# A change to a kernel

A Trainium2 kernel in raw Bass for eight cores. Each change is traced through the code before it is run; then its result is given, and at the end why.

## The inputs

From the reference program:

~~~python
kernel_name = 'mk_dlrm_tower_d1_rec_r8_9e8cac'
~~~

The reference program's inputs, by name, type and shape, before any split over the cores:

~~~text
dense_ctx: float32 [2048, 16]
ids: int32 [2048, 40]
tbl_0: float32 [12500, 32]
tbl_1: float32 [125000, 32]
tbl_2: float32 [12500, 32]
tbl_3: float32 [1250, 32]
tbl_4: float32 [125000, 32]
tbl_5: float32 [1250, 32]
tbl_6: float32 [1000, 32]
tbl_7: float32 [1250, 32]
tbl_8: float32 [1000, 32]
tbl_9: float32 [1250, 32]
tbl_10: float32 [1000, 32]
tbl_11: float32 [1000, 32]
tbl_12: float32 [1000, 32]
tbl_13: float32 [125000, 32]
tbl_14: float32 [125000, 32]
tbl_15: float32 [1000, 32]
tbl_16: float32 [12500, 32]
tbl_17: float32 [12500, 32]
tbl_18: float32 [1250, 32]
tbl_19: float32 [1000, 32]
tbl_20: float32 [12500, 32]
tbl_21: float32 [1000, 32]
tbl_22: float32 [1000, 32]
tbl_23: float32 [1000, 32]
tbl_24: float32 [125000, 32]
tbl_25: float32 [1000, 32]
tbl_26: float32 [12500, 32]
tbl_27: float32 [12500, 32]
tbl_28: float32 [125000, 32]
tbl_29: float32 [12500, 32]
tbl_30: float32 [12500, 32]
tbl_31: float32 [1000, 32]
tbl_32: float32 [1250, 32]
tbl_33: float32 [1000, 32]
tbl_34: float32 [12500, 32]
tbl_35: float32 [12500, 32]
tbl_36: float32 [1000, 32]
tbl_37: float32 [1000, 32]
tbl_38: float32 [12500, 32]
tbl_39: float32 [1000, 32]
W_top1: float32 [32, 512]
b_top1: float32 [512]
W_top2: float32 [512, 256]
b_top2: float32 [256]
W_top3: float32 [256, 1]
L0_rec_W: float32 [780, 32, 32]
L0_rec_dense_w: float32 [780, 16]
L0_rec_dense_b: float32 [16]
L0_rec_gamma: float32 [16]
L0_rec_beta: float32 [16]
~~~

## The kernel

This version passes the check below.

~~~python
from contextlib import ExitStack
import concourse.bass as bass
from concourse import mybir
F32 = mybir.dt.float32
F32R = mybir.dt.float32r
I32 = mybir.dt.int32
U16 = mybir.dt.uint16
ALU = mybir.AluOpType
ACT = mybir.ActivationFunctionType
CORES = 8
P = 128
BATCH = 2048
NB = BATCH // CORES
BT = NB // P
FIELDS = 40
E = 32
D = 16
LN_EPS = 0.001
HID1, HID2 = 512, 256
M1, M2 = HID1 // P, HID2 // P
CF = P // E
CHUNKS = FIELDS // CF
BATCHES = [(J, Is) for J in range(CHUNKS) for Is in [(I, I + 1) if I < J else (I,) for I in range(0, J + 1, 2)]]
OPS = [(J, [(r, I) for r in rs for I in Is if CF * I + r < CF * J + CF - 1]) for J, Is in BATCHES for rs in ((0, 1), (2, 3))]
NO, N_BATCH = len(OPS), len(BATCHES)
FIRST_BATCH = [min(b for b in range(N_BATCH) if BATCHES[b][0] == J) for J in range(CHUNKS)]
UNIT0 = [sum(len(us) for _, us in OPS[:o]) for o in range(NO)]
NU = sum(len(us) for _, us in OPS)
W_BLOCK0 = [J * (J + 1) // 2 for J in range(CHUNKS + 1)]
T_RING, PROD_RING, RED_LAG = 3, 6, 2
def tile_of(o, n):
    return (n + len(OPS[o - 1][1]) * (o % 2)) % CF
TILE_UNITS = [[UNIT0[o] + n for o in range(NO) for n in range(len(OPS[o][1])) if tile_of(o, n) == tile]
              for tile in range(CF)]
FIELDS_1000 = [6, 8, 10, 11, 12, 15, 19, 21, 22, 23, 25, 31, 33, 36, 37, 39]
FIELDS_1250 = [3, 5, 7, 9, 18, 32]
GATHER_FIELDS = [f for f in range(FIELDS) if f not in FIELDS_1000 + FIELDS_1250]
HOT_CHUNKS = (0, 2, 3, 6, 8, 9)
HOT_K = {0: 8, 2: 8, 3: 8, 6: 8, 8: 10, 9: 10}
HOT_N = {0: 4, 2: 4, 3: 4, 6: 4, 8: 4, 9: 2}
ONES = [(J, k) for J in HOT_CHUNKS for k in range(HOT_K[J])]
ONES_RING = 12
DVE_HOT = (0, 2)
ACT_HOT = (3, 6, 8, 9)
ROW_BLOCKS = 10
GATHER_CHUNKS = (1, 4, 5, 7, 9)
GATHER_C0 = {1: 0, 4: 0, 5: 0, 7: 0, 9: 2}
ORDER = (FIELDS_1000[0:4] + GATHER_FIELDS[0:4] + FIELDS_1000[4:12] + GATHER_FIELDS[4:12] + FIELDS_1000[12:16]
         + GATHER_FIELDS[12:16] + FIELDS_1250 + GATHER_FIELDS[16:18])
TBL0 = {J: sum(HOT_N[i] * HOT_K[i] for i in HOT_CHUNKS if i < J) for J in HOT_CHUNKS}
TBL_BLOCKS = sum(HOT_N[i] * HOT_K[i] for i in HOT_CHUNKS)
W_CHUNKS = [0, 3, 5, 7, 8, CHUNKS]
W_PARTS = [(W_BLOCK0[a], W_BLOCK0[b]) for a, b in zip(W_CHUNKS, W_CHUNKS[1:])]
DW_CHUNKS = [0, 4, 6, 8, CHUNKS]
DW_PARTS = [(UNIT0[2 * FIRST_BATCH[a]], UNIT0[2 * FIRST_BATCH[b]] if b < CHUNKS else NU)
            for a, b in zip(DW_CHUNKS, DW_CHUNKS[1:])]
LOADS = [
    ('idx', 0), ('row_no', 0), ('ids', 0), ('ids', 3), ('table', 0), ('ident', 0), ('w', 0), ('ids', 2), ('table', 2),
    ('dw', 0), ('table', 3), ('w', 1), ('ids', 6), ('w', 2), ('dw', 1), ('table', 6), ('ids', 8), ('w', 3), ('table', 8),
    ('dw', 2), ('ids', 9), ('table', 9), ('w', 4), ('const', 0), ('dw', 3),
]
_PAIRS = [('ones', q) for q, (J, k) in enumerate(ONES) if J in ACT_HOT and k % 2 == 0]
ACT_STEPS = (_PAIRS[0:2] + [('copy', 0), ('copy', 1)] + _PAIRS[2:3] + [('copy', 2)] + _PAIRS[3:4] + [('copy', 3)]
             + _PAIRS[4:5] + [('copy', 4)] + _PAIRS[5:7] + [('copy', 5)] + _PAIRS[7:8] + [('copy', 6)]
             + _PAIRS[8:11] + [('copy', 7)] + _PAIRS[11:13] + [('copy', 8)] + _PAIRS[13:18] + [('copy', 9)])
PE_AFTER = {FIRST_BATCH[J] - 1: J for J in range(1, CHUNKS)}
WARM_START, WARM_NORM = 34, 3
ADD_BEFORE = 1
def dlrm_tower(nc, dram, y_out):
    with ExitStack() as stack:
        def sb(name, shape, dt=F32):
            return stack.enter_context(nc.sbuf_tensor(name, shape, dt))
        def psum(name, shape):
            return stack.enter_context(nc.psum_tensor(name, shape, F32))
        def sem(name):
            return stack.enter_context(nc.semaphore(name))
        t_ps = psum("t_ps", [P, T_RING, 2, 2, NB])
        h_ps = psum("h_ps", [P, 512])
        plain_ps = psum("plain_ps", [P, 2, NB])
        w = sb("w", [P, W_BLOCK0[CHUNKS], P])
        dw = sb("dw", [P, NU * D])
        idx = sb("idx", [P, len(GATHER_FIELDS) * BT], I32)
        x_rows = sb("x_rows", [P, len(GATHER_CHUNKS), BT, P])
        hot_ids = sb("hot_ids", [P, len(HOT_CHUNKS), CF * NB], U16)
        row_no = sb("row_no", [P, 2, ROW_BLOCKS])
        hot_tbl = sb("hot_tbl", [P, TBL_BLOCKS, E])
        hot_ones = sb("hot_ones", [P, ONES_RING, CF, NB])
        one = sb("one", [P, 1])
        x_cols = sb("x_cols", [P, CHUNKS, NB])
        prod = sb("prod", [P, PROD_RING, CF, NB])
        ident = sb("ident", [P, P])
        warm = sb("warm", [P, NB], F32R)
        h_sb = sb("h_sb", [P, NB])
        sel_sb = sb("sel_sb", [P, D])
        sel_t = sb("sel_t", [D, P])
        centre = sb("centre", [D, D])
        sel_c = sb("sel_c", [P, D])
        stats = sb("stats", [P, BT, 6])
        mv = sb("mv", [P, BT, 2])
        eps = sb("eps", [P, 1])
        std = sb("std", [P, BT])
        inv = sb("inv", [P, BT])
        no_use = sb("no_use", [P, 1])
        scaled = sb("scaled", [D, NB])
        normed = sb("normed", [D, NB])
        gamma_sb = sb("gamma_sb", [D, 1])
        beta_sb = sb("beta_sb", [D, 1])
        cat_t = sb("cat_t", [2 * D, NB])
        a1 = sb("a1", [P, M1, NB])
        a2 = sb("a2", [P, M2, NB])
        y_sb = sb("y_sb", [1, NB])
        w1_sb = sb("w1_sb", [2 * D, HID1])
        b1_sb = sb("b1_sb", [P, M1])
        w2_sb = sb("w2_sb", [P, M1, HID2])
        b2_sb = sb("b2_sb", [P, M2])
        w3_sb = sb("w3_sb", [P, M2])
        s_ids = sem("s_ids")
        s_ident_in = sem("s_ident_in")
        s_dw = [sem(f"s_dw{n}") for n in range(len(DW_PARTS))]
        s_const = sem("s_const")
        s_row_no = sem("s_row_no")
        s_hot_ids = {J: sem(f"s_hot_ids{J}") for J in HOT_CHUNKS}
        s_hot_tbl = {J: sem(f"s_hot_tbl{J}") for J in HOT_CHUNKS}
        s_ones_dve = sem("s_ones_dve")
        s_ones_act = sem("s_ones_act")
        s_far = sem("s_far")
        s_one = sem("s_one")
        s_picked = sem("s_picked")
        s_w = [sem(f"s_w{n}") for n in range(len(W_PARTS))]
        s_x = {J: sem(f"s_x{J}") for J in GATHER_CHUNKS}
        s_warm = sem("s_warm")
        s_plain = sem("s_plain")
        s_cols = sem("s_cols")
        s_t = sem("s_t")
        s_prod = sem("s_prod")
        s_red = sem("s_red")
        s_ones = sem("s_ones")
        s_h = sem("s_h")
        s_z = sem("s_z")
        s_eps = sem("s_eps")
        s_stats = sem("s_stats")
        s_var = sem("s_var")
        s_inv = sem("s_inv")
        s_beta = sem("s_beta")
        s_centre = sem("s_centre")
        s_sel_c = sem("s_sel_c")
        s_centred = sem("s_centred")
        s_scaled = sem("s_scaled")
        s_inv_cols = sem("s_inv_cols")
        s_normed = sem("s_normed")
        s_std = sem("s_std")
        s_h1 = sem("s_h1")
        s_a1 = sem("s_a1")
        s_h2 = sem("s_h2")
        s_a2 = sem("s_a2")
        s_yps = sem("s_yps")
        s_y = sem("s_y")
        s_out = sem("s_out")
        CONSTS = [(sel_sb[:], "sel"), (sel_t[:], "sel_t"), (centre[:], "centre"), (gamma_sb[:], "gamma"),
                  (beta_sb[:], "beta"), (cat_t[D:2 * D, :], "ctx_in"), (w1_sb[:], "w1"), (b1_sb[:], "b1"), (w2_sb[:], "w2"),
                  (b2_sb[:], "b2"), (w3_sb[:], "w3")]
        N_CONST = len(CONSTS)
        GATHERED = {J: 16 * BT * (CF - GATHER_C0[J]) for J in GATHER_CHUNKS}
        def slots_of(o):
            n = len(OPS[o][1])
            if len(BATCHES[o // 2][1]) == 1:
                return t_ps[:, o % T_RING, 0:n, 0, :]
            return t_ps[:, o % T_RING].rearrange("p n s b -> p (n s) b")[:, 0:n, :]
        t_banks = t_ps[:].rearrange("p o n s b -> p (o n) (s b)")
        z_ps = plain_ps[:, 0, 0:BT * D].rearrange("p (t d) -> p t d", d=D)
        sel_c_ps = plain_ps[:, 1, 0:D]
        centred_ps = t_banks[0:D, 0, 0:NB]
        inv_ps = t_banks[0:D, 1, 0:NB]
        h1_ps = [t_banks[:, 2 + m, 0:NB] for m in range(M1)]
        h2_ps = [[t_banks[:, 0, 0:P], t_banks[:, 1, 0:P]], [h_ps[:, 0:P], plain_ps[:, 0, 0:P]]]
        y_ps = [t_banks[0:1, 2, 0:P], t_banks[0:1, 3, 0:P]]
        block = stack.enter_context(nc.Block())
        @block.sync
        def _(sp):
            for step, n in LOADS:
                if step == 'ids':
                    h, cols = HOT_CHUNKS.index(n), HOT_N[n] * NB
                    sp.dma_start(hot_ids[:, h, 0:cols],
                                 dram["hot_ids"][h:h + 1, 0:cols].to_broadcast([P, cols])).then_inc(s_hot_ids[n], 16)
                elif step == 'row_no':
                    sp.dma_start(row_no[:].rearrange("p s k -> p (s k)"), dram["row_no"]).then_inc(s_row_no, 16)
                elif step == 'ident':
                    sp.dma_start(ident[:, :], dram["ident"]).then_inc(s_ident_in, 16)
                elif step == 'idx':
                    sp.dma_start(idx[:, :], dram["ids_in"]).then_inc(s_ids, 16)
                elif step == 'table':
                    b0, b1 = TBL0[n], TBL0[n] + HOT_N[n] * HOT_K[n]
                    sp.dma_start(hot_tbl[:, b0:b1, :].rearrange("p b e -> p (b e)"),
                                 dram["hot_tables"][:, b0 * E:b1 * E]).then_inc(s_hot_tbl[n], 16)
                elif step == 'w':
                    g0, g1 = W_PARTS[n]
                    sp.dma_start(w[:, g0:g1, :].rearrange("p g c -> p (g c)"), dram["w"][:, g0 * P:g1 * P]).then_inc(s_w[n], 16)
                elif step == 'dw':
                    cols = slice(DW_PARTS[n][0] * D, DW_PARTS[n][1] * D)
                    sp.dma_start(dw[:, cols], dram["dw"][:, cols]).then_inc(s_dw[n], 16)
                else:
                    for dst, src in CONSTS:
                        sp.dma_start(dst, dram[src]).then_inc(s_const, 16)
            sp.wait_ge(s_y, BT)
            sp.dma_start(y_out, y_sb[:, :]).then_inc(s_out, 16)
            sp.wait_ge(s_out, 16)
        @block.gpsimd
        def _(pool):
            pool.wait_ge(s_ids, 16)
            at = -1
            for n, J in enumerate(GATHER_CHUNKS):
                for t in range(BT):
                    for c in range(GATHER_C0[J], CF):
                        at += 1
                        pool.indirect_dma_start(
                            x_rows[:, n, t, E * c:E * c + E], None, dram[f"tbl_{ORDER[CF * J + c]}"],
                            bass.IndirectOffsetOnAxis(ap=idx[:, at:at + 1], axis=0),
                        ).then_inc(s_x[J], 16)
        @block.scalar
        def _(act):
            def copy_y(t):
                act.wait_ge(s_yps, t + 1)
                nc.scalar.activation(y_sb[:, t * P:t * P + P], y_ps[t], ACT.Copy).then_inc(s_y, 1)
            act.wait_ge(s_row_no, 16)
            act.wait_ge(s_one, 1)
            pairs = 0
            for step, n in ACT_STEPS:
                if step == 'copy':
                    if n in GATHER_CHUNKS:
                        act.wait_ge(s_plain, sum(J in GATHER_CHUNKS for J in range(n + 1)))
                    else:
                        act.wait_ge(s_picked, ONES.index((n, HOT_K[n] - 1)) + 1)
                    nc.scalar.activation(x_cols[:, n, :], plain_ps[:, 0, :], ACT.Copy).then_inc(s_cols, 1)
                    continue
                J, k0 = ONES[n]
                cols = HOT_N[J] * NB
                if k0 == 0:
                    act.wait_ge(s_hot_ids[J], 16)
                slot = n % ONES_RING
                act.wait_ge(s_picked, n + 2 - ONES_RING)
                for k in (k0, k0 + 1):
                    last = nc.scalar.activation(hot_ones[:, slot + k - k0].rearrange("p c b -> p (c b)")[:, 0:cols],
                                                hot_ids[:, HOT_CHUNKS.index(J), 0:cols], ACT.Abs, bias=row_no[:, 1, k:k + 1])
                last.then_inc(s_far, 1)
                pairs += 1
                act.wait_ge(s_far, pairs)
                both = hot_ones[:, slot:slot + 2].rearrange("p s c b -> p s (c b)")[:, :, 0:cols]
                nc.scalar.activation(both, both, ACT.Relu, bias=one[:, 0:1], scale=-1.0).then_inc(s_ones_act, 1)
            act.wait_ge(s_const, 16 * N_CONST)
            act.wait_ge(s_eps, 1)
            nc.scalar.activation(no_use[:, :], eps[:, :], ACT.Sqrt)
            nc.scalar.activation(cat_t[0:D, :], beta_sb[:, :].to_broadcast([D, NB]), ACT.Copy).then_inc(s_beta, 1)
            act.wait_ge(s_centre, 1)
            nc.scalar.activation(sel_c[:, :], sel_c_ps, ACT.Copy).then_inc(s_sel_c, 1)
            act.wait_ge(s_red, NO)
            nc.scalar.activation(h_sb[:, :], h_ps[:, 0:NB], ACT.Copy).then_inc(s_h, 1)
            act.wait_ge(s_var, 1)
            nc.scalar.activation(std[:, :], mv[:, :, 1], ACT.Sqrt, bias=eps[:, :]).then_inc(s_std, 1)
            for m in range(M1):
                act.wait_ge(s_h1, m + 1)
                nc.scalar.activation(a1[:, m, :], h1_ps[m], ACT.Relu, bias=b1_sb[:, m:m + 1]).then_inc(s_a1, 1)
            for t in range(BT):
                rows = slice(t * P, t * P + P)
                for m in range(M2):
                    act.wait_ge(s_h2, M2 * t + m + 1)
                    nc.scalar.activation(a2[:, m, rows], h2_ps[t][m], ACT.Relu, bias=b2_sb[:, m:m + 1]).then_inc(s_a2, 1)
                if t:
                    copy_y(t - 1)
            copy_y(BT - 1)
        @block.vector
        def _(dve):
            nc.vector.memset(warm[:, :].bitcast(F32), 1.0).then_inc(s_warm, 1)
            nc.vector.memset(h_ps[:, 0:NB], 1.0).then_inc(s_ones, 1)
            nc.vector.memset(one[:, :], 1.0).then_inc(s_one, 1)
            nc.vector.memset(eps[:, :], LN_EPS).then_inc(s_eps, 1)
            dve.wait_ge(s_row_no, 16)
            for q, (J, k) in enumerate(ONES):
                if J not in DVE_HOT:
                    continue
                if k == 0:
                    dve.wait_ge(s_hot_ids[J], 16)
                if q >= ONES_RING:
                    dve.wait_ge(s_picked, q + 1 - ONES_RING)
                nc.vector.tensor_scalar(hot_ones[:, q % ONES_RING].rearrange("p c b -> p (c b)"),
                                        hot_ids[:, HOT_CHUNKS.index(J), :], row_no[:, 0, k:k + 1], None,
                                        ALU.is_equal).then_inc(s_ones_dve, 1)
            for o, (J, units) in enumerate(OPS):
                n = len(units)
                if o == 2 * FIRST_BATCH[J]:
                    dve.wait_ge(s_cols, J + 1)
                dve.wait_ge(s_t, o + 1)
                if o >= PROD_RING:
                    dve.wait_ge(s_red, o + 1 - PROD_RING)
                xj = x_cols[:, J, :].rearrange("p (u b) -> p u b", u=1).to_broadcast([P, n, NB])
                nc.vector.tensor_tensor(prod[:, o % PROD_RING, 0:n, :], slots_of(o), xj, ALU.mult).then_inc(s_prod, 1)
            dve.wait_ge(s_z, 1)
            for t in range(BT):
                last = nc.vector.bn_stats(stats[:, t, :], z_ps[:, t, :])
            last.then_inc(s_stats, 1)
            dve.wait_ge(s_stats, 1)
            for t in range(BT):
                last = nc.vector.bn_aggr(mv[:, t, :], stats[:, t, :])
            last.then_inc(s_var, 1)
            dve.wait_ge(s_const, 16 * N_CONST)
            dve.wait_ge(s_centred, 1)
            nc.vector.tensor_scalar(scaled[:, :], centred_ps, gamma_sb[:, 0:1], None, ALU.mult).then_inc(s_scaled, 1)
            dve.wait_ge(s_std, 1)
            nc.vector.reciprocal(inv[:, :], std[:, :]).then_inc(s_inv, 1)
            dve.wait_ge(s_scaled, 1)
            dve.wait_ge(s_inv_cols, 1)
            nc.vector.tensor_tensor(normed[:, :], inv_ps, scaled[:, :], ALU.mult).then_inc(s_normed, 1)
        @block.tensor
        def _(pe):
            def keep_up(n, spare):
                for _ in range(n):
                    nc.tensor.matmul(spare, warm[:, 0:P], warm[:, :], start=True, stop=True)
            def bring(J):
                if J:
                    pe.wait_ge(s_cols, J)
                if J in HOT_CHUNKS:
                    pe.wait_ge(s_hot_tbl[J], 16)
                    for k in range(HOT_K[J]):
                        q = ONES.index((J, k))
                        if J in DVE_HOT:
                            pe.wait_ge(s_ones_dve, sum(i in DVE_HOT for i, _ in ONES[:q + 1]))
                        elif k % 2 == 0:
                            pe.wait_ge(s_ones_act, sum(i in ACT_HOT for i, _ in ONES[:q + 2]) // 2)
                        for c in range(HOT_N[J]):
                            last = nc.tensor.matmul(plain_ps[E * c:E * c + E, 0, :], hot_tbl[:, TBL0[J] + c * HOT_K[J] + k, :],
                                                    hot_ones[:, q % ONES_RING, c, :], start=(k == 0),
                                                    stop=(k == HOT_K[J] - 1), tile_position=(0, E * c))
                        last.then_inc(s_picked, 1)
                if J in GATHER_CHUNKS:
                    if J == GATHER_CHUNKS[0]:
                        pe.wait_ge(s_ident_in, 16)
                    pe.wait_ge(s_x[J], GATHERED[J])
                    c0 = E * GATHER_C0[J]
                    for t in range(BT):
                        last = nc.tensor.matmul(plain_ps[c0:P, 0, t * P:t * P + P], x_rows[:, GATHER_CHUNKS.index(J), t, c0:P],
                                                ident[:, :], start=True, stop=True, tile_position=(0, c0))
                    last.then_inc(s_plain, 1)
            def interact(b):
                J, Is = BATCHES[b]
                pair = (2 * b, 2 * b + 1)
                for n, (first, _) in enumerate(W_PARTS):
                    if b == FIRST_BATCH[J] and W_BLOCK0[J] == first:
                        pe.wait_ge(s_w[n], 16)
                if J in Is:
                    pe.wait_ge(s_cols, J + 1)
                if pair[1] >= T_RING:
                    pe.wait_ge(s_prod, pair[1] + 1 - T_RING)
                for slot, I in enumerate(Is):
                    for o in pair:
                        mine = [r for r, of in OPS[o][1] if of == I]
                        for r in mine:
                            rows = slice(E * r, E * r + E)
                            last = nc.tensor.matmul(t_ps[:, o % T_RING, r % 2, slot, :], w[rows, W_BLOCK0[J] + I, :],
                                                    x_cols[rows, I, :], start=True, stop=True, tile_position=(E * r, 0))
                        if slot == len(Is) - 1:
                            last.then_inc(s_t, 1)
            def reduce(o):
                pe.wait_ge(s_prod, o + 1)
                if o == 0:
                    pe.wait_ge(s_ones, 1)
                for part, (first, _) in enumerate(DW_PARTS):
                    if UNIT0[o] == first:
                        pe.wait_ge(s_dw[part], 16)
                for n in range(len(OPS[o][1])):
                    u, tile = UNIT0[o] + n, tile_of(o, n)
                    last = nc.tensor.matmul(h_ps[E * tile:E * tile + D, 0:NB], dw[:, u * D:u * D + D],
                                            prod[:, o % PROD_RING, n, :], start=(u == TILE_UNITS[tile][0]),
                                            stop=(u == TILE_UNITS[tile][-1]), tile_position=(0, E * tile))
                last.then_inc(s_red, 1)
            pe.wait_ge(s_warm, 1)
            keep_up(WARM_START, plain_ps[:, 1, :])
            for b in range(N_BATCH):
                if b == 0:
                    bring(0)
                interact(b)
                if b in PE_AFTER:
                    bring(PE_AFTER[b])
                if b >= RED_LAG:
                    reduce(2 * (b - RED_LAG))
                    reduce(2 * (b - RED_LAG) + 1)
            pe.wait_ge(s_const, 16 * N_CONST)
            pe.wait_ge(s_cols, CHUNKS)
            nc.tensor.matmul(sel_c_ps, sel_t[:, :], centre[:, :], start=True, stop=True).then_inc(s_centre, 1)
            for o in range(2 * (N_BATCH - RED_LAG), NO):
                reduce(o)
            def output(t):
                for m in range(M2):
                    pe.wait_ge(s_a2, M2 * t + m + 1)
                    last = nc.tensor.matmul(y_ps[t], w3_sb[:, m:m + 1], a2[:, m, t * P:t * P + P],
                                            start=(m == 0), stop=(m == M2 - 1))
                last.then_inc(s_yps, 1)
            def add_inputs(m):
                nc.tensor.matmul(h1_ps[m], w1_sb[:, m * P:m * P + P], cat_t[:, :], start=True, stop=False)
            pe.wait_ge(s_beta, 1)
            for m in range(ADD_BEFORE):
                add_inputs(m)
            pe.wait_ge(s_sel_c, 1)
            pe.wait_ge(s_h, 1)
            for t in range(BT):
                last = nc.tensor.matmul(z_ps[:, t, :], h_sb[:, t * P:t * P + P], sel_sb[:, :], start=True, stop=True)
            last.then_inc(s_z, 1)
            nc.tensor.matmul(centred_ps, sel_c[:, :], h_sb[:, :], start=True, stop=True).then_inc(s_centred, 1)
            for m in range(ADD_BEFORE, M1):
                add_inputs(m)
            pe.wait_ge(s_inv, 1)
            for t in range(BT):
                last = nc.tensor.matmul(inv_ps[:, t * P:t * P + P], inv[:, t:t + 1].to_broadcast([P, D]), ident[:, :],
                                        start=True, stop=True)
            last.then_inc(s_inv_cols, 1)
            keep_up(WARM_NORM, h_ps[:, NB:2 * NB])
            pe.wait_ge(s_normed, 1)
            for m in range(M1):
                nc.tensor.matmul(h1_ps[m], w1_sb[0:D, m * P:m * P + P], normed[:, :],
                                 start=False, stop=True).then_inc(s_h1, 1)
            for t in range(BT):
                rows = slice(t * P, t * P + P)
                for q in range(M1):
                    if t == 0:
                        pe.wait_ge(s_a1, q + 1)
                    for m in range(M2):
                        last = nc.tensor.matmul(h2_ps[t][m], w2_sb[:, q, m * P:m * P + P], a1[:, q, rows],
                                                start=(q == 0), stop=(q == M1 - 1))
                        if q == M1 - 1:
                            last.then_inc(s_h2, 1)
                if t:
                    output(t - 1)
            output(BT - 1)
def kernel(**inputs):
    import numpy as np
    from concourse.bass_utils import run_bass_kernel_spmd
    nc = bass.Bass("TRN2", target_bir_lowering=False)
    x = {n: np.ascontiguousarray(a) for n, a in inputs.items()}
    hot_fields = {J: ORDER[CF * J:CF * J + HOT_N[J]] for J in HOT_CHUNKS}
    assert all(x[f"tbl_{f}"].shape[0] <= P * HOT_K[J] for J in HOT_CHUNKS for f in hot_fields[J])
    ids = x["ids"][:, ORDER].reshape(CORES, BT, P, CHUNKS, CF)
    low = np.ascontiguousarray(ids).view(np.uint16)[..., 0::2]
    low = low.reshape(CORES, BT, P, CHUNKS, CF)
    hot_ids = low[:, :, :, list(HOT_CHUNKS)].transpose(0, 3, 4, 1, 2).reshape(CORES, len(HOT_CHUNKS), CF * NB)
    gathered = [ids[:, t, :, J, c] for J in GATHER_CHUNKS for t in range(BT) for c in range(GATHER_C0[J], CF)]
    ids = np.stack(gathered, axis=-1)
    ctx = x["dense_ctx"].reshape(CORES, NB, D).transpose(0, 2, 1)
    pair = {}
    for i in range(FIELDS):
        for j in range(i + 1, FIELDS):
            pair[i, j] = len(pair)
    w = np.zeros((CF, E, W_BLOCK0[CHUNKS], CF, E), np.float32)
    dw_units = np.zeros((CF, NU, D), np.float32)
    for o, (J, units) in enumerate(OPS):
        for n, (r, I) in enumerate(units):
            for c in range(CF):
                if CF * I + r < CF * J + c:
                    a, b = ORDER[CF * I + r], ORDER[CF * J + c]
                    p = pair[min(a, b), max(a, b)]
                    w[r, :, W_BLOCK0[J] + I, c] = x["L0_rec_W"][p] if a < b else x["L0_rec_W"][p].T
                    dw_units[c, UNIT0[o] + n] = x["L0_rec_dense_w"][p]
    dw = np.repeat(dw_units.reshape(CF, NU * D), E, axis=0)
    hot_tables = np.zeros((TBL_BLOCKS, P, E), np.float32)
    for J in HOT_CHUNKS:
        for c, f in enumerate(hot_fields[J]):
            rows = np.zeros((HOT_K[J] * P, E), np.float32)
            rows[:x[f"tbl_{f}"].shape[0]] = x[f"tbl_{f}"]
            b0 = TBL0[J] + c * HOT_K[J]
            hot_tables[b0:b0 + HOT_K[J]] = rows.reshape(HOT_K[J], P, E)
    hot_tables = hot_tables.transpose(1, 0, 2).reshape(P, TBL_BLOCKS * E)
    row_no = np.arange(P * ROW_BLOCKS, dtype=np.float32).reshape(ROW_BLOCKS, P).T
    row_no = np.concatenate([row_no, -row_no], axis=1)
    sel = np.zeros((P, D), np.float32)
    for r in range(CF):
        sel[E * r:E * r + D] = np.eye(D, dtype=np.float32)
    sel[D] = x["L0_rec_dense_b"]
    centre = (np.eye(D) - 1 / D).astype(np.float32)
    shared = {
        **{f"tbl_{f}": x[f"tbl_{f}"] for f in GATHER_FIELDS}, "hot_tables": hot_tables,
        "w": w.reshape(P, -1), "dw": dw, "sel": sel, "sel_t": sel.T, "centre": centre, "row_no": row_no,
        "gamma": x["L0_rec_gamma"].reshape(D, 1), "beta": x["L0_rec_beta"].reshape(D, 1),
        "w1": x["W_top1"], "b1": x["b_top1"].reshape(M1, P).T,
        "w2": x["W_top2"].reshape(M1, P, HID2).transpose(1, 0, 2), "b2": x["b_top2"].reshape(M2, P).T,
        "w3": x["W_top3"].reshape(M2, P).T, "ident": np.eye(P, dtype=np.float32),
    }
    shared = {n: np.ascontiguousarray(a) for n, a in shared.items()}
    by_core = [{**shared, "ids_in": np.ascontiguousarray(ids[c]),
                "hot_ids": np.ascontiguousarray(hot_ids[c]), "ctx_in": np.ascontiguousarray(ctx[c])}
               for c in range(CORES)]
    dram = {n: nc.dram_tensor(f"{n}_dram", a.shape, mybir.dt.from_np(a.dtype), kind="ExternalInput").ap()
            for n, a in by_core[0].items()}
    y = nc.dram_tensor("y", (1, NB), F32, kind="ExternalOutput").ap()
    dlrm_tower(nc, dram, y)
    r = run_bass_kernel_spmd(nc, [{f"{n}_dram": a for n, a in arrays.items()} for arrays in by_core],
                             core_ids=list(range(CORES)))
    return np.concatenate([r.results[c]["y"].reshape(NB, 1) for c in range(CORES)])
~~~

## The check

Each version is built for the chip and then run in the instruction-level simulator with its race detector on. The run must end, and the outputs must be finite and agree with the reference within bounds. A version can fail by a data race, a semaphore race, a deadlock, NaN or inf, wrong values, a read of memory that it has not written, or a refusal by the build. The simulator fills memory that was never written with NaN and refuses most reads of bytes that still belong to an earlier tile.

## Change 1, to the kernel above

~~~diff
--- before.py
+++ after.py
@@ -64,6 +64,7 @@
              + _PAIRS[4:5] + [('copy', 4)] + _PAIRS[5:7] + [('copy', 5)] + _PAIRS[7:8] + [('copy', 6)]
              + _PAIRS[8:11] + [('copy', 7)] + _PAIRS[11:13] + [('copy', 8)] + _PAIRS[13:18] + [('copy', 9)])
 PE_AFTER = {FIRST_BATCH[J] - 1: J for J in range(1, CHUNKS)}
+PACE = 512
 WARM_START, WARM_NORM = 34, 3
 ADD_BEFORE = 1
 def dlrm_tower(nc, dram, y_out):
@@ -101,6 +102,7 @@
         std = sb("std", [P, BT])
         inv = sb("inv", [P, BT])
         no_use = sb("no_use", [P, 1])
+        no_use_cols = sb("no_use_cols", [P, PACE])
         scaled = sb("scaled", [D, NB])
         normed = sb("normed", [D, NB])
         gamma_sb = sb("gamma_sb", [D, 1])
@@ -206,6 +208,7 @@
             sp.wait_ge(s_out, 16)
         @block.gpsimd
         def _(pool):
+            nc.gpsimd.memset(no_use_cols[:, :], 1.0)
             pool.wait_ge(s_ids, 16)
             at = -1
             for n, J in enumerate(GATHER_CHUNKS):
@@ -216,6 +219,8 @@
                             x_rows[:, n, t, E * c:E * c + E], None, dram[f"tbl_{ORDER[CF * J + c]}"],
                             bass.IndirectOffsetOnAxis(ap=idx[:, at:at + 1], axis=0),
                         ).then_inc(s_x[J], 16)
+                        if at < len(GATHER_FIELDS) * BT - 1:
+                            nc.gpsimd.tensor_tensor(no_use_cols[:, :], no_use_cols[:, :], no_use_cols[:, :], ALU.mult)
         @block.scalar
         def _(act):
             def copy_y(t):
~~~

### Trace

1. The diff, hunk by hunk.
- `PACE = 512` is a new constant.
- `no_use_cols` is a new SBUF tensor, [128, 512] F32, 2048 bytes per partition.
- `nc.gpsimd.memset(no_use_cols[:, :], 1.0)` comes first on the Pool queue, with no increment.
- After each indirect DMA, when `at < len(GATHER_FIELDS) * BT - 1`, a Pool `tensor_tensor` multiplies `no_use_cols` by itself in place, with no increment or wait.

2. Space. The large tensors in bytes per partition are: w 28160, dw 210·64 = 13440, x_rows 5120, hot_ids 12288, hot_tbl 188·128 = 24064, hot_ones 49152, x_cols 10240 and prod 24576, together 167040. The tail (ident, warm, h_sb, scaled, normed, cat_t, a1, a2, y_sb, w1, w2 and small ones) adds about 20000. The sum of about 187000 plus 2048 stays well under about 208 KiB.

3. Operand legality. All three operands are SBUF F32 tiles of 128 partitions with unit step and start at partition 0. No PSUM is named. A floating multiply of two tensors is an elementwise operation. Nothing in these operands looks refusable.

4. Loop trips. GATHER_FIELDS has 40 - 16 - 6 = 18 fields, so there are 36 gathers. Chunks 1, 4, 5 and 7 give 2·4 = 8 each and chunk 9 gives 2·2 = 4, and the sum is 36. At the first trip `at` = 0 and a multiply follows. At a middle trip, `at` = 17, another follows. At the last, `at` = 35 is not below 35, so none follows. That makes 35 multiplies. `idx[:, at:at + 1]` remains unchanged, because the new block does not alter `at`.

5. Semaphores. Each gather still carries `.then_inc(s_x[J], 16)`, and the increment is attached to the DMA, before the new line. The s_x[1] total is 8·16 = 128, equal to `GATHERED[1]` = 16·2·4. For chunk 9 it is 4·16 = 64 = 16·2·2. No multiply waits on another engine, so Pool always reaches the next gather. PE's `wait_ge(s_x[J], GATHERED[J])` is met later, without a cycle.

6. Does any other engine or DMA touch the new bytes? `no_use_cols` is a tensor of its own, and no line outside the Pool block names it. It is allocated on the stack until the kernel ends, so no tile shares it. The gathers read `idx` and write `x_rows`. DVE may contend for the shared SBUF port, which costs time only.

7. Values. The memset writes every column on all partitions before the multiplies in program order. 1.0·1.0 = 1.0 through all 35 trips, so growth and NaN are both excluded provided the writes are seen.

8. Is the same-engine chain ordered? The memset writes all 512 columns. Multiply 0 reads and rewrites them, and multiply 1 reads what multiply 0 wrote. No semaphore lies between them. The only wait is `pool.wait_ge(s_ids, 16)`, which a load satisfies and which says nothing of the memset. On VectorE and ScalarE such a chain is held by waits, as in `act.wait_ge(s_far, pairs)` before the Relu and `dve.wait_ge(s_stats, 1)`.

9. Pool has its own statement. The Trainium skill's GPSIMD engine reference says that core k serves partitions 16k to 16k+15 of every instruction and starts its share of the next instruction when its share of the present one is finished. Its hazard is a read of partitions that a different core wrote. Here input and output both span partitions 0..127 with the same start, so partition 20, for example, is written and read by core 1 in each instruction. No byte crosses cores. The intervening gather makes its descriptors on Pool cores and touches none of these columns. The stated hazard therefore does not reach this chain. The page also says that completion gates only whoever waits on it, so whether the detector demands a semaphore on a same-core Pool chain remains a residual risk.

10. Pace effects on the rest. Gathers are issued later. `bring(1)` waits for 128 on s_x[1], and the later steps wait likewise. Every consumer is ordered by count, so a delay cannot expose an earlier access. The last gather has no multiply behind it.

11. Weighing. Space, legality, counts and data flow hold. The riskiest new access is the in-place read of `no_use_cols` after the unsignalled Pool write. It rests on each core handling its own 16 partitions in turn. If the detector treats Pool like VectorE, a data race would come first. The forecast is a narrow pass.

Verdict before the run: it passes the check (chance of passing: 58 in 100).

### Result

The version failed with a data race.

~~~text
RaceCondition: Single-core race (core 0)
READ(no_use_cols) without proper synchronization with prior op WRITE(no_use_cols) which is Pool instruction #5, but this READ is only synchronized with Pool instructions through #4.
Prior Instruction I-86 :  PL Memset out=[dt.float32@no_use_cols_set:[[512, 128], [1, 512]]] mode=Const constant=1065353216 
Current Instruction I-90 :  PL TensorTensor out=[dt.float32@no_use_cols_set:[[512, 128], [1, 512]]] in=[dt.float32@no_use_cols_set:[[512, 128], [1, 512]], dt.float32@no_use_cols_set:[[512, 128], [1, 512]]] op=AluOpType.mult 
~~~

## Trying a fix

Step 8 names the missing link: I-86, the memset and Pool instruction #5, is unsignalled, while I-90, the first multiply, reads its bytes ordered only through #4. Every later multiply has the same gap. Each needs a Pool wait on its predecessor's completion; a new semaphore counts memset and multiplies.

~~~diff
--- before.py
+++ after.py
@@ -159,4 +159,5 @@
         s_y = sem("s_y")
         s_out = sem("s_out")
+        s_pace = sem("s_pace")
         CONSTS = [(sel_sb[:], "sel"), (sel_t[:], "sel_t"), (centre[:], "centre"), (gamma_sb[:], "gamma"),
                   (beta_sb[:], "beta"), (cat_t[D:2 * D, :], "ctx_in"), (w1_sb[:], "w1"), (b1_sb[:], "b1"), (w2_sb[:], "w2"),
@@ -209,5 +210,5 @@
         @block.gpsimd
         def _(pool):
-            nc.gpsimd.memset(no_use_cols[:, :], 1.0)
+            nc.gpsimd.memset(no_use_cols[:, :], 1.0).then_inc(s_pace, 1)
             pool.wait_ge(s_ids, 16)
             at = -1
@@ -221,5 +222,7 @@
                         ).then_inc(s_x[J], 16)
                         if at < len(GATHER_FIELDS) * BT - 1:
-                            nc.gpsimd.tensor_tensor(no_use_cols[:, :], no_use_cols[:, :], no_use_cols[:, :], ALU.mult)
+                            pool.wait_ge(s_pace, at + 1)
+                            nc.gpsimd.tensor_tensor(no_use_cols[:, :], no_use_cols[:, :], no_use_cols[:, :],
+                                                    ALU.mult).then_inc(s_pace, 1)
         @block.scalar
         def _(act):
~~~

The memset brings `s_pace` to 1, and the multiply at `at` waits for `at + 1` and then adds 1. The last, at 34, waits for 35 and leaves 36, so no wait is unreachable. Every in-place read and write follows its predecessor's completion. One semaphore is added and no SBUF. The remaining risk is a second fault that the first report hid; the gathers and their counts are unchanged. Chance of passing: 94 in 100.

The patched version passed the check.

The run confirms that the waits close the chain of the memset and all 35 multiplies, though the patched version was not run on a chip. The patch cures the reported fault and keeps every multiply and `PACE`. It gives up the freedom of one Q7 core to start the next multiply while another core still finishes the last.

## Why change 1 failed

Queue order on Pool does not, for the race detector, order a read after an earlier Pool write; a wait on the writer's increment does. That rule comes from the message, and the passing run agrees. Before the change the Pool block held only the wait on `s_ids` and the gathers, with no compute chain to order.

Only the checker objects, as far as results go: both accesses cover 128 partitions from the same start, so no Q7 core reads another's partitions, and nothing outside the filler reads `no_use_cols`, so even a stale value could not reach `y`. A chip was not run.

The trace in hindsight. Step 8 set down the right pair and asked the right question. Step 9 then took the absence of a cross-core hazard on silicon as nearly enough for the race detector, without a line that orders the read. The same page of the Trainium skill, the GPSIMD engine reference, says that completion gates whoever waits on the semaphore, and here nothing waited. Step 11 named a data race as the first failure to expect and still forecast a narrow pass.

Step 7's condition "provided the writes are seen" was never discharged for the race detector, since no wait stood behind it. The gap between successive multiplies was not reported by a run of its own; the patched version closes it together with the first. The recounts hold: 167040 bytes for the large tensors, 36 gathers, 35 multiplies, and 128 for `s_x[1]`.

To carry over. When a change adds compute instructions on VectorE, ScalarE or Pool that read or rewrite what an earlier one on the same engine wrote, look for a wait or an explicit drain that covers the writer before the next access. The increment may sit on the writer or on a later compute instruction of the same queue, as `last.then_inc(s_far, 1)` covers both `ACT.Abs` activations before the Relu. Matching Q7 core partitions do not satisfy the race detector.
